# A change to a kernel

A Trainium2 kernel in raw Bass. Each change is traced through the code before it is run; then its result is given, and at the end why.

## The inputs

The reference program's inputs, by name, type and shape:

~~~text
x: float32 [4, 512, 128]
ctx_1024: float32 [4, 77, 128]
mask_1xSxS2_ff0: float32 [1, 512, 77]
L0_attn_wq: float32 [128, 128]
L0_attn_bq: float32 [128]
L0_attn_wk: float32 [128, 128]
L0_attn_bk: float32 [128]
L0_attn_wv: float32 [128, 128]
L0_attn_bv: float32 [128]
L0_attn_wo: float32 [128, 128]
L0_attn_bo: float32 [128]
L0_xattn_Wq: float32 [128, 128]
L0_xattn_bq: float32 [128]
L0_xattn_Wk: float32 [128, 128]
L0_xattn_bk: float32 [128]
L0_xattn_Wv: float32 [128, 128]
L0_xattn_bv: float32 [128]
L0_xattn_Wo: float32 [128, 128]
L0_xattn_bo: float32 [128]
L0_ffn_gate_w: float32 [128, 8]
L0_ffn_gate_b: float32 [8]
L0_ffn_w1: float32 [8, 128, 1024]
L0_ffn_b1: float32 [8, 1024]
L0_ffn_w2: float32 [8, 512, 128]
L0_ffn_b2: float32 [8, 128]
L1_attn_wq: float32 [128, 128]
L1_attn_bq: float32 [128]
L1_attn_wk: float32 [128, 128]
L1_attn_bk: float32 [128]
L1_attn_wv: float32 [128, 128]
L1_attn_bv: float32 [128]
L1_attn_wo: float32 [128, 128]
L1_attn_bo: float32 [128]
L1_xattn_kernel_q: float32 [128, 128]
L1_xattn_bias_q: float32 [128]
L1_xattn_kernel_k: float32 [128, 128]
L1_xattn_bias_k: float32 [128]
L1_xattn_kernel_v: float32 [128, 128]
L1_xattn_bias_v: float32 [128]
L1_ffn_w1: float32 [512, 128]
L1_ffn_conv_w: float32 [512, 1, 3]
L1_ffn_conv_b: float32 [512]
L1_ffn_w2: float32 [128, 512]
~~~

## The kernel

This version passes the check below. Parts that the changes do not touch are left out, as marked.

~~~python
from contextlib import ExitStack
import math
import numpy as np
import concourse.bass as bass
from concourse import mybir
from concourse.alu_op_type import AluOpType as ALU
ACT = mybir.ActivationFunctionType
AX = mybir.AxisListType
F32 = mybir.dt.float32
BF16 = mybir.dt.bfloat16
I32 = mybir.dt.int32
U32 = mybir.dt.uint32
P = 128
NB, S, D = 4, 512, 128
QT = S // P
NT = NB * QT
# ... lines 17 to 29 left out
MT = 2 * NT + NE
BUSY_TILES = MT - 1
ROW = D + 2
REGION = NT * P + 2 * P
# ... lines 34 to 53 left out
        self.name, self.ln, self.order, self.keys, self.causal = name, ln, order, keys, causal
# ... lines 55 to 70 left out
A0, X0, A1 = Attention("A0", 0, 0, S, True), Attention("X0", 1, 1, SC, False), Attention("A1", 3, 2, S, False)
# ... lines 72 to 74 left out
        self.ln = ln
M0, X1, F1 = Layer(2), Layer(4), Layer(5)
LAST_NORMS = ((X1, 0), (F1, 0), (X1, 1), (F1, 1), (X1, 2), (X1, 3), (F1, 2), (F1, 3))
def norm_number(ln, b):
    return 4 * ln + b if ln < X1.ln else 4 * X1.ln + [(a.ln, k) for a, k in LAST_NORMS].index((ln, b))
def norm_ahead(ln, b, apart):
    n = norm_number(ln, b)
# ... lines 82 to 84 left out
LAST_F1 = [norm_number(F1.ln, b) for b in range(NB)]
# ... lines 86 to 169 left out
def build(nc, d, out):
    es = ExitStack()
    with es:
# ... lines 173 to 185 left out
        xs = sb("x_sb", [P, NT, D])
# ... lines 187 to 193 left out
        ident = sb("ident", [P, P])
# ... lines 195 to 200 left out
        routed_rows = sb("routed_rows", [P, NT, ROW])
        vraw = routed_rows[:].rearrange("p t d -> p (t d)")[:, 0:NT * D].rearrange("p (t d) -> p t d", t=NT)
# ... lines 203 to 215 left out
        for a in ATTS:
            wts[a.name] = {k: sb(f"{a.name}_{k}", [P, D]) for k in ("wq", "wk", "wv", "wo")}
            wts[a.name] |= {k: sb(f"{a.name}_{k}", [P, 1]) for k in ("bq", "bk", "bv")}
# ... lines 219 to 234 left out
        before = sb("before", [P, P], BF16)
        iota_e = sb("iota_e", [P, NE])
        iota_t = sb("iota_t", [P, MT])
        region_at, token_at, dead_at = sb("region_at", [P, NE]), sb("token_at", [P, NT]), sb("dead_at", [P, MT])
# ... lines 239 to 243 left out
        top_v = sb("top_v", [P, NT, 2])
        picked = sb("picked", [P, 2, NT, NE])
        routed = sb("routed", [P, NT, NE], BF16)
        small = {k: sb(f"moe_{k}", [P, NE]) for k in ("count", "tiles", "cum")}
        routed_sum = sb("routed_sum", [P, NB, NE], BF16)
        place = sb("place", [P, NT, NE])
        place_of = sb("place_of", [P, 2, NT, NE])
        place_f = sb("place_f", [P, 2, NT])
        place_u = sb("place_u", [P, 2, NT], U32)
# ... lines 253 to 257 left out
        gate = sb("gate", [P, 2, NT])
        gate_t = sb("gate_t", [P, 2, NT])
# ... lines 260 to 290 left out
        bank_pv = ps("bank_pv", [P, S])
        scr_xn = nc.dram_tensor("routed_tokens", [DEAD + 2 * P, ROW], F32).ap()
        scr_y = nc.dram_tensor("expert_outputs", [DUMP + 2 * NT * P, D], F32).ap()
# ... lines 294 to 300 left out
        s_stat, s_aggr, s_var, s_rstd = sem("s_stat"), sem("s_aggr"), sem("s_var"), sem("s_rstd")
# ... lines 302 to 317 left out
        def moments_dve(e, ln, b):
            n = norm_number(ln, b)
# ... lines 320 to 325 left out
            for j in range(QT):
                e.bn_stats(stats[:, j, :], tile_of(4 * b + j)).then_inc(s_stat, 1)
            e.wait_ge(s_stat, QT * (n + 1))
# ... lines 329 to 335 left out
        def normalise(e, ln, b):
            n, ahead = norm_number(ln, b), norm_ahead(ln, b, 1)
# ... lines 338 to 346 left out
        def norm_pool(e, ln, b):
            e.wait_ge(s_var, norm_number(ln, b) + 1)
# ... lines 349 to 380 left out
        def norm_pe(e, ln, b):
            n = norm_number(ln, b)
# ... lines 383 to 387 left out
            for j in range(QT):
                i = e.transpose(bank[:, j * P:(j + 1) * P], normal(ln, b)[:, j, :], ident[:])
            i.then_inc(is_filled(("normed", n)), 1)
            turned_at[n] = filled(("normed", n))
        def norm_act(e, ln, b):
            n = norm_number(ln, b)
# ... lines 394 to 402 left out
        def turned_x(e, ln, b):
            n = norm_number(ln, b)
# ... lines 405 to 549 left out
        def pv_pe(e, g, kt):
# ... lines 551 to 560 left out
            for h in range(HG):
                mm = e.matmul(bank_pv[VW * h:VW * (h + 1), q0:S], vsl[0:a.kp, slot, kt, h, :],
# ... lines 563 to 567 left out
        def pv_out_act(e, g):
# ... lines 569 to 571 left out
            e.copy(oT[:, g % 2], bank_pv[:]).then_inc(s["pv_out"], 1)
        def finish_pe(e, g):
            e.wait_ge(s["pv_out"], g + 1)
            bank = take_bank(e, ("finish", g), out=1)
            for j in range(QT):
                i = e.transpose(bank[:, j * P:(j + 1) * P], oT[:, g % 2, j * P:(j + 1) * P], ident[:])
# ... lines 578 to 591 left out
        def merge_pe(e, a, b):
# ... lines 593 to 596 left out
            for j in range(QT):
                i = e.transpose(bank[:, j * P:(j + 1) * P], otok[:, b % 2, j, :], ident[:])
# ... lines 599 to 1003 left out
        def stage0_pe(e, b):
            x, w = turned_x(e, 0, b), wts["A0"]
            for i, t in enumerate((w["wq"], wsw[0], w["wk"], wsw[1])):
                wait(e, s["up_dve"], 4 * (b - 1) + i + 1)
                e.matmul(up_banks[i], t[:], x, start=True, stop=True).then_inc(s["up_in"], 1)
            wait(e, s["up_act"], b)
            for j in range(QT):
                i = e.matmul(bank_pv[:, j * D:(j + 1) * D], x[:, j * P:(j + 1) * P], w["wv"][:], start=True, stop=True)
            i.then_inc(s["up_in"], 1)
            xnT_free[b] = (s["up_in"], 5 * (b + 1))
        def stage0_dve(e, b):
            for z in range(2):
                e.wait_ge(s["up_in"], 5 * b + 2 * z + 1)
                wait(e, s["roped"], 2 * (b - 1) + z + 1)
                e.scalar_tensor_tensor(probs[:, 0, z], up_banks[2 * z], wts["A0"]["bk" if z else "bq"][:], cos_sin[:, 0],
                                       ALU.add, ALU.mult).then_inc(s["up_dve"], 1)
                e.wait_ge(s["up_in"], 5 * b + 2 * z + 2)
                e.scalar_tensor_tensor(probs[:, 0, 2 + z], up_banks[2 * z + 1], bsw[z][:], cos_sin[:, 1],
                                       ALU.add, ALU.mult).then_inc(s["up_dve"], 1)
        def rest0_dve(e, b):
            for z in range(2):
                n = 2 * b + z
                e.wait_ge(s["part1"], n + 1)
                wait(e, s["part3"], n - 1)
                e.tensor_tensor(rest[:, z], roped(z), parts[:, z, 0], ALU.subtract).then_inc(s["rest"], 1)
        def roped_pool(e, b):
            for z in range(2):
                e.wait_ge(s["up_dve"], 4 * b + 2 * z + 2)
                wait(e, s["rest"], 2 * (b - 1) + z + 1)
                e.tensor_tensor(roped(z), probs[:, 0, z], probs[:, 0, 2 + z], ALU.add).then_inc(s["roped"], 1)
        def part3_pool(e, b):
            for z in range(2):
                e.wait_ge(s["part2"], 2 * b + z + 1)
                wait(e, s["stacked_k" if z else "stacked_q"], 16 * RUNS * b)
                e.tensor_tensor(parts[:, z, 2], rest[:, z], parts[:, z, 1], ALU.subtract).then_inc(s["part3"], 1)
        def stage0_act(e, b):
            e.wait_ge(s["up_in"], 5 * (b + 1))
            e.copy(vraw[:, QT * b:QT * (b + 1)].rearrange("p q d -> p (q d)"), bank_pv[:]).then_inc(s["up_act"], 1)
            for z in range(2):
                e.wait_ge(s["roped"], 2 * b + z + 1)
                wait(e, s["stacked_k" if z else "stacked_q"], 16 * RUNS * b)
                e.copy(parts[:, z, 0], roped(z)).then_inc(s["part1"], 1)
            for z in range(2):
                e.wait_ge(s["rest"], 2 * b + z + 1)
                e.copy(parts[:, z, 1], rest[:, z]).then_inc(s["part2"], 1)
        def stage1_pe(e, b):
            x, w = turned_x(e, A1.ln, b), wts["A1"]
            for i, t in enumerate((w["wq"], w["wk"])):
                if b:
                    e.wait_ge(s["up_act"], NB + 3 * (b - 1) + i + 1)
                e.matmul(up_banks[2 * i], t[:], x, start=True, stop=True).then_inc(s["up_in"], 1)
            if b:
                e.wait_ge(s["up_act"], NB + 3 * b)
            for j in range(QT):
                i = e.matmul(bank_pv[:, j * D:(j + 1) * D], x[:, j * P:(j + 1) * P], w["wv"][:], start=True, stop=True)
            i.then_inc(s["up_in"], 1)
            xnT_free[4 * A1.ln + b] = (s["up_in"], 5 * NB + 3 * (b + 1))
        def stage1_act(e, b):
            for z in range(2):
                e.wait_ge(s["up_in"], 5 * NB + 3 * b + z + 1)
                e.wait_ge(s["stacked_k" if z else "stacked_q"], stacked_by(A1, b, z) - 16 * RUNS)
                bias = wts["A1"]["bk" if z else "bq"][:]
                e.activation(parts[:, z, 0], up_banks[2 * z], ACT.Identity, bias=bias).then_inc(s["part1"], 1)
                e.wait_ge(s["rest"], qf_read_by(A1, b, z))
                e.activation(qf[:, z], up_banks[2 * z], ACT.Identity, bias=bias).then_inc(s["up_act"], 1)
            e.wait_ge(s["up_in"], 5 * NB + 3 * (b + 1))
            e.copy(vraw[:, QT * b:QT * (b + 1)].rearrange("p q d -> p (q d)"), bank_pv[:]).then_inc(s["up_act"], 1)
            for z in range(2):
                e.wait_ge(s["rest"], split_number(A1, b, z) + 1)
                e.copy(parts[:, z, 1], rest[:, z]).then_inc(s["part2"], 1)
        def split1_dve(e, b):
            for z in range(2):
                e.wait_ge(s["part1"], split_number(A1, b, z) + 1)
                e.wait_ge(s["up_act"], NB + 3 * b + z + 1)
                if b:
                    e.wait_ge(s["part3"], split_number(A1, b - 1, z) + 1)
                e.tensor_tensor(rest[:, z], qf[:, z], parts[:, z, 0], ALU.subtract).then_inc(s["rest"], 1)
            for z in range(2):
                e.wait_ge(s["part2"], split_number(A1, b, z) + 1)
                e.tensor_tensor(parts[:, z, 2], rest[:, z], parts[:, z, 1], ALU.subtract).then_inc(s["part3"], 1)
        def all_maxima_pe(e, g):
            for k in range(len(layer(g).items)):
                max_pe(e, g, k)
# ... lines 1087 to 1094 stand in the diff
            norm_pe(e, 0, 2)
            stage0_pe(e, 1)
            norm_pe(e, 0, 3)
            stage0_pe(e, 2)
            all_maxima_pe(e, 0)
            stage0_pe(e, 3)
            turn_pe(e, 0)
            all_maxima_pe(e, 1)
            e.wait_ge(s["rest"], 2 * NB)
            e.wait_ge(s["up_act"], NB)
            e.wait_ge(s_out_w, 16 * len(out_loads))
            e.wait_ge(s_soon, 16 * len(soon))
            for g in STREAMS[0]:
                unit_pe(e, g)
            end_pe(e, STREAMS[0][-1])
        def first_stream_dve(e):
            moments_dve(e, 0, 0)
            normalise(e, 0, 0)
            moments_dve(e, 0, 1)
            normalise(e, 0, 1)
            e.wait_ge(s_w, 16 * len(loads))
            stage0_dve(e, 0)
            moments_dve(e, 0, 2)
            rest0_dve(e, 0)
            normalise(e, 0, 2)
            stage0_dve(e, 1)
            moments_dve(e, 0, 3)
            rest0_dve(e, 1)
            normalise(e, 0, 3)
            stage0_dve(e, 2)
            rest0_dve(e, 2)
            all_maxima_dve(e, 0)
            stage0_dve(e, 3)
            turn_dve(e, 0)
            rest0_dve(e, 3)
            all_maxima_dve(e, 1)
            for g in STREAMS[0]:
                unit_dve(e, g)
            end_dve(e, STREAMS[0][-1])
        def first_stream_act(e):
            norm_act(e, 0, 0)
            norm_act(e, 0, 1)
            stage0_act(e, 0)
            norm_act(e, 0, 2)
            stage0_act(e, 1)
            norm_act(e, 0, 3)
            stage0_act(e, 2)
            stage0_act(e, 3)
            for g in STREAMS[0]:
                unit_act(e, g)
            end_act(e, STREAMS[0][-1])
        def first_stream_pool(e):
            norm_pool(e, 0, 0)
            norm_pool(e, 0, 1)
            e.memset(vsl[:], 0.0).then_inc(s_padded, 1)
            e.wait_ge(s_padded, 1)
            e.memset(vsl[:, :, :, :, HD:HD + 1], 1.0).then_inc(s_padded, 1)
            e.wait_ge(s_padded, 2)
            for b in range(NB):
                roped_pool(e, b)
                if b + 2 < NB:
                    norm_pool(e, 0, b + 2)
                part3_pool(e, b)
                bias_pool(e, A0, b)
                if b == 0:
                    values_pool(e, 0)
                if b == 2:
                    neg_of(e, 0)
            neg_of(e, 1)
            for g in STREAMS[0]:
                unit_pool(e, g)
            norm_pool(e, M0.ln, 2)
            for t in range(QT, QT + 2):
                scatter_pool(e, t)
            norm_pool(e, M0.ln, 3)
            for t in range(QT + 2, NT):
                scatter_pool(e, t)
        def first_stream_sp(e):
            for b in range(NB):
                if b == NB - 1:
                    shift_sp(e, 0)
                for z in range(2):
                    stack_dma(e, A0, b, z)
                if b == 0:
                    e.wait_ge(s_filled0, 16 * len(fills_of(A0)))
                    for g in range(UNITS):
                        load_sp(e, g)
# ... lines 1182 to 1187 stand in the diff
            stage1_pe(e, 1)
            all_maxima_pe(e, 32)
            turn_pe(e, 32)
            norm_pe(e, A1.ln, 2)
            for k in range(len(A1.items) // 2):
                max_pe(e, 33, k)
            e.wait_ge(s["up_act"], NB + 6)
            away[3] = 0
            for g in STREAMS[1]:
                unit_pe(e, g)
            last_layers_pe(e)
        def second_stream_dve(e):
            combine_dve(e, 2, 0)
            moments_dve(e, A1.ln, 0)
            normalise(e, A1.ln, 0)
            split1_dve(e, 0)
            combine_dve(e, 2, 1)
            moments_dve(e, A1.ln, 1)
            normalise(e, A1.ln, 1)
            combine_dve(e, 2, 2)
            moments_dve(e, A1.ln, 2)
            all_maxima_dve(e, 32)
            turn_dve(e, 32)
            split1_dve(e, 1)
            normalise(e, A1.ln, 2)
            for k in range(len(A1.items) // 2):
                max_dve(e, 33, k)
            for g in STREAMS[1]:
                unit_dve(e, g)
            last_layers_dve(e)
        def second_stream_act(e):
            norm_act(e, A1.ln, 0)
            stage1_act(e, 0)
            stack_dma(e, A1, 0, 1)
            norm_act(e, A1.ln, 1)
            stage1_act(e, 1)
            norm_act(e, A1.ln, 2)
            for g in STREAMS[1]:
                unit_act(e, g)
            last_layers_act(e)
        def second_stream_pool(e):
            norm_pool(e, A1.ln, 0)
            norm_pool(e, A1.ln, 1)
            norm_pool(e, A1.ln, 2)
            values_pool(e, 32)
            neg_of(e, 32)
            bias_pool(e, A1, 0)
            bias_pool(e, A1, 1)
            bias_pool(e, A1, 2)
            for end in (0, S + 1):
                i = e.memset(f_xT[:, :, end:end + 1], 0.0)
            i.then_inc(f["ends"], 1)
            for g in STREAMS[1]:
                unit_pool(e, g)
            last_layers_pool(e)
        def second_stream_sp(e):
            fetch_sp(e)
            stack_dma(e, A1, 0, 0)
            for g in range(32, 36):
                load_sp(e, g)
            shift_sp(e, 32)
            for z in range(2):
                stack_dma(e, A1, 1, z)
            for g in STREAMS[1]:
                unit_sp(e, g)
        m = {n: sem(f"M0_{n}") for n in """logits top top_at top_f picked routed sum_in
            place placed zero_at zeros tokens floor cum tile_le tile_held tile_f tile_at tile_row tile_e y_at
            diff expo plus recip gates zeroed scattered xT xT_out gated_half gated plain_half plain silu act actT actT_out y_in y_out
            weighed""".split()}
        m |= {n: [sem(f"M0_{n}{i}") for i in range(2)] for n in ("tile_in", "stored")}
        m["got"] = [sem(f"M0_got{i}") for i in range(NB)]
        def gate_pe(e, b):
            x, key = turned_x(e, M0.ln, b), ("gate", b)
            if b == 0:
                e.wait_ge(s_later, 16 * len(later))
            bank = take_bank(e, key, out=10 if short[0] else 0)
            for j in range(QT):
                i = e.matmul(bank[:, j * NE:(j + 1) * NE], x[:, j * P:(j + 1) * P], gate_w[:], start=True, stop=True)
            i.then_inc(is_filled(key), 1)
            xnT_free[norm_number(M0.ln, b)] = filled(key)
# ... lines 1268 to 1413 left out
                    gated(t + 1, ex)
                if t + 2 < BUSY_TILES:
                    turned(t + 2)
                if t + 1 < BUSY_TILES:
                    product(t + 1, ex)
                output(t, ex)
            e.wait_ge(m["gates"], 1)
        def codes(e):
            return [e.value_load(tile_e[0:1, c:c + 1], min_val=0, max_val=NE ** (CODED + 1) - 1) for c in range(MT // CODED)]
        def experts(code, t):
            return {t + n: (code[t // CODED] >> (3 * n)) & (NE - 1) for n in range(CODED)}
        def combine_dve(e, ln, b):
            e.wait_ge(m["got"][b], 16)
            for k in range(2):
                for j in range(QT):
                    xj = x_tile(4 * b + j).rearrange("p o d -> p (o d)")
                    if k:
                        e.wait_ge(m["weighed"], 2 * QT * b + j + 1)
                    e.scalar_tensor_tensor(xj, got[:, bass.ds(4 * b + j, 1), k].rearrange("p o d -> p (o d)"),
                                           gate[:, k, bass.ds(4 * b + j, 1)], xj, ALU.mult, ALU.add).then_inc(m["weighed"], 1)
            e.wait_ge(m["weighed"], 2 * QT * (b + 1))
            e.sem_inc(x_done["M0"], 1)
        act = oT[:, 0]
        actT = okT
        silu = probs[:, 0, 0:2]
        y_sb = probs[:, 0, 2:4, 0:D]
        x_in = probs[:, 1, 0:2, 0:ROW]
        x_inT = probs[:, 1, 2:4, 0:P]
        got = w12[:, 0:4].rearrange("p a n -> p (a n)").rearrange("p (t k d) -> p t k d", t=NT, k=2)
        hid = [(bank_max[0], bank_max[1]), (bank_st[1], bank_st[2])]
        y_bank = bank_st[0]
        t_bank = bank_st[3]
        def scatter_pool(e, t):
            b = t // QT
            if t % QT == 0:
                tiles = slice(QT * b, QT * (b + 1))
                e.wait_ge(m["placed"], b + 1)
                e.tensor_copy(routed_rows[:, tiles, D], token_at[:, tiles]).then_inc(m["tokens"], 1)
                e.wait_ge(m["tokens"], b + 1)
            for k in range(2):
                e.indirect_dma_start(scr_xn, bass.IndirectOffsetOnAxis(ap=place_u[:, k, t:t + 1], axis=0),
                                     routed_rows[:, t, :], None).then_inc(m["scattered"], 16)
        def pads_pool(e):
            e.wait_ge(s["stacked_q"], stacked_by(X0, NB - 1, 0))
            e.wait_ge(s["stacked_k"], stacked_by(X0, NB - 1, 1))
            e.memset(pads, 0.0).then_inc(m["zeroed"], 1)
            e.wait_ge(m["zeroed"], 1)
            e.iota(pads[:, :, D], pattern=[[2, PADS]], base=0, channel_multiplier=0, allow_small_or_imprecise_dtypes=True)                .then_inc(m["zeroed"], 1)
        def moe_pool(e, ln):
            for t in range(BUSY_TILES):
                e.wait_ge(m["y_at"], t + 1)
                e.wait_ge(m["y_out"], FREE + t + 1)
                e.indirect_dma_start(scr_y, bass.IndirectOffsetOnAxis(ap=y_at[:, t:t + 1], axis=0),
                                     y_sb[:, t % 2], None).then_inc(m["stored"][t % 2], 16)
        def moe_pe(e, ln):
            weights_pe(e)
            e.wait_ge(m["tile_e"], CODED + 2)
            code = codes(e)
            def turn(t):
                e.wait_ge(m["tile_in"][t % 2], 16 * (t // 2 + 1))
                wait(e, m["xT_out"], t)
                e.transpose(bank_misc[:, 0:P], x_in[:, t % 2, 0:D], ident[:]).then_inc(m["xT"], 1)
            def hidden(t, ex, z):
                if z == 1:
                    e.wait_ge(m["xT_out"], t + 1)
                    wait(e, m["act"], t - 1)
                e.matmul(hid[t % 2][z], x_inT[:, t % 2],
                         w1[:, bass.ds(ex[t], 1), z * FF:(z + 1) * FF].rearrange("p o n -> p (o n)"),
                         start=True, stop=True).then_inc(m["gated_half" if z else "plain_half"], 1)
            def turn_act(t):
                e.wait_ge(m["act"], t + 1)
                wait(e, m["actT_out"], t)
                for c in range(FC):
                    mm = e.transpose(t_bank[:, c * P:(c + 1) * P], act[:, c * P:(c + 1) * P], ident[:])
                mm.then_inc(m["actT"], 1)
            def output(t, ex):
                e.wait_ge(m["actT_out"], t + 1)
                e.wait_ge(m["y_out"], FREE + t)
                for c in range(FC):
                    mm = e.matmul(y_bank[:, 0:D], actT[:, c * P:(c + 1) * P],
# ... lines 1494 to 1499 stand in the diff
            for z in (1, 0):
                hidden(0, ex, z)
            for t in range(BUSY_TILES):
                if t + 1 < BUSY_TILES:
                    if t + 1 not in ex:
                        ex |= experts(code, t + 1)
                    hidden(t + 1, ex, 1)
                turn_act(t)
                if t + 2 < BUSY_TILES:
                    turn(t + 2)
                if t + 1 < BUSY_TILES:
                    hidden(t + 1, ex, 0)
                output(t, ex)
        def moe_act(e, ln):
            e.wait_ge(m["diff"], 1)
            e.activation(gate_t[:, 1], gate_t[:, 0], ACT.Exp).then_inc(m["expo"], 1)
            def gate_part(t):
                e.wait_ge(m["gated"], t + 1)
                e.activation(silu[:, t % 2], silu[:, t % 2], ACT.Silu).then_inc(m["silu"], 1)
            def turned_act(t):
                e.wait_ge(m["actT"], t + 1)
                e.copy(actT[:], t_bank).then_inc(m["actT_out"], 1)
            gate_part(0)
            for t in range(BUSY_TILES):
                turned_act(t)
                if t + 1 < BUSY_TILES:
                    gate_part(t + 1)
        def moe_sp(e):
            e.wait_ge(s["scores"], exps_at(2 * UN))
            e.dma_start(b1_plain, halves[:, :, 0].to_broadcast([P, NE, FF])).then_inc(s_biases, 16)
            e.dma_start(b2, d["M0_b2"].rearrange("o (e d) -> o e d", e=NE).to_broadcast([P, NE, D])).then_inc(s_biases, 16)
            e.wait_ge(m["zeroed"], 2)
            e.dma_start(scr_xn[DEAD:DEAD + 2 * P, :].rearrange("(n p) d -> p n d", p=P), pads[:, NE:PADS])                .then_inc(s_zero, 16)
            e.wait_ge(m["zero_at"], 1)
            for n in range(NE):
                row = e.value_load(zero_row[0:1, n:n + 1], min_val=0, max_val=DEAD - P)
                e.dma_start(scr_xn[bass.ds(row, P), :], pads[:, n]).then_inc(m["zeros"], 16)
            e.wait_ge(s_zero, 16)
            e.wait_ge(m["zeros"], 16 * NE)
            e.wait_ge(m["tile_row"], 1)
            e.wait_ge(m["scattered"], 16 * 2 * NT)
            for t in range(BUSY_TILES):
                row = e.value_load(tile_row[0:1, t:t + 1], min_val=0, max_val=DEAD + P)
                if t > 1:
                    e.wait_ge(m["xT"], t - 1)
                    e.wait_ge(m["y_at"], t - 1)
                e.dma_start(x_in[:, t % 2], scr_xn[bass.ds(row, P), :]).then_inc(m["tile_in"][t % 2], 16)
        def fetch_sp(e):
            for k in range(2):
                e.wait_ge(m["stored"][k], 16 * len(range(k, BUSY_TILES, 2)))
            for b in range(NB):
                e.dma_start(got[:, QT * b:QT * (b + 1)], scr_y[DUMP + 2 * S * b:DUMP + 2 * S * (b + 1), :]
                            .rearrange("(j p k) d -> p j k d", p=P, k=2)).then_inc(m["got"][b], 16)
        c = {n: sem(f"X1_{n}") for n in "neg shifted probs sum_in sums".split()}
        def cross_k_pe(e):
            bank = take_bank(e, "cross_k", out=4)
            e.matmul(bank[:, 0:NB * SC], xw["wk"][:], ctxT[:], start=True, stop=True).then_inc(is_filled("cross_k"), 1)
        def cross_k_act(e):
            e.wait_ge(*filled("cross_k"))
            e.activation(x_kT[:], bank_of("cross_k")[:, 0:NB * SC], ACT.Identity, bias=xb_["bk"][:])\
                .then_inc(is_emptied("cross_k"), 1)
        def cross_v_pe(e):
            bank = take_bank(e, "cross_v", out=3)
            for b in range(NB):
                i = e.matmul(bank[0:SC, b * D:(b + 1) * D], ctxT[:, b * SC:(b + 1) * SC], xw["wv"][:], start=True, stop=True)
            i.then_inc(is_filled("cross_v"), 1)
        def cross_v_dve(e):
            e.wait_ge(*filled("cross_v"))
            e.tensor_tensor(x_v[:], bank_of("cross_v")[0:SC].rearrange("p (b d) -> p b d", b=NB),
                            x_bv[0:SC].unsqueeze(1).to_broadcast([SC, NB, D]), ALU.add).then_inc(is_emptied("cross_v"), 1)
        def cross_q_pe(e, b):
            x = turned_x(e, X1.ln, b)
            key = ("cross_q", b)
            bank = take_bank(e, key, out=4)
            e.matmul(bank[:], xw["wq"][:], x, start=True, stop=True).then_inc(is_filled(key), 1)
            xnT_free[norm_number(X1.ln, b)] = filled(key)
        def cross_q_act(e, b):
            e.wait_ge(*filled(("cross_q", b)))
            if b:
                e.wait_ge(*filled(("cross_score", b - 1)))
# ... lines 1580 to 1615 left out
        def cross_turn_pe(e, b):
# ... lines 1617 to 1619 left out
            for j in range(QT):
                i = e.transpose(bank[0:SC, j * P:(j + 1) * P], x_p[:, j], ident[:])
# ... lines 1622 to 1674 left out
        def scales_dve(e, b):
            e.wait_ge(s_xn, norm_number(F1.ln, b) + 1)
# ... lines 1677 to 1693 left out
        f_tb = bank_pv[:].bitcast(BF16)
        def conv_pe(e, t):
            b, j = t // QT, t % QT
            e.wait_ge(*emptied(("normed", norm_number(F1.ln, b))))
# ... lines 1698 to 1753 left out
        def last_layers_pe(e):
# ... lines 1755 to 1768 left out
            for t in range(NT):
# ... lines 1770 to 1783 left out
                if t + 3 < NT:
                    conv_pe(e, t + 3)
                out_pe(e, t)
        def last_layers_act(e):
# ... lines 1788 to 1795 left out
            for t in range(NT):
                turned_h_act(e, t)
                if t + 1 < NT:
# ... lines 1799 to 1812 left out
                if t + 3 < NT:
                    silu_act(e, t + 3)
        def last_layers_dve(e):
# ... lines 1816 to 1823 left out
            for t in range(NT):
                if t == 6:
                    moments_dve(e, F1.ln, 3)
                if t + 2 < NT:
# ... lines 1828 to 1851 left out
        for _, _, n in part_srcs:
# ... lines 1853 to 1864 left out
        def parts_in_dma(e):
            for (src, _, n), o in zip(part_srcs, at):
                e.dma_start(bias_in[:, o:o + n // P], src.rearrange("o (p c) -> (o p) c", p=P)).then_inc(s_pin, 16)
        def parts_out_sp(e):
            e.wait_ge(s_p, 5)
            e.wait_ge(s_padb, 1)
            for (_, dst, n), o in zip(part_srcs, at):
# ... lines 1872 to 1877 left out
        def loads_of(a, names):
            return [(wts[a.name][k][:], d[f"{a.name}_{k}"]) for k in names]
# ... lines 1880 to 1909 left out
        def _(e):
# ... lines 1911 to 1915 left out
        def _(e):
# ... lines 1917 to 1920 left out
            e.dma_start(xs[:, QT:NT], tokens[:, QT:NT]).then_inc(s_x, 16)
# ... lines 1922 to 1935 left out
        def _(e):
# ... lines 1937 to 1947 left out
            e.iota(token_at[:], pattern=[[2 * P, NT]], base=DUMP, channel_multiplier=2, allow_small_or_imprecise_dtypes=True)
            e.iota(iota_t[:], pattern=[[1, MT]], base=0, channel_multiplier=0, allow_small_or_imprecise_dtypes=True)
            e.memset(ident[:], 1.0).then_inc(s_const, 1)
            e.wait_ge(s_const, 1)
            e.affine_select(out=ident[:], in_=ident[:], compare_op=ALU.is_equal, fill=0.0, base=0,
# ... lines 1953 to 1969 left out
            e.tensor_copy(identb[:], ident[:]).then_inc(s_const, 1)
# ... lines 1971 to 1974 left out
        def _(e):
# ... lines 1976 to 1981 left out
        def _(e):
# ... lines 1983 to 1985 left out
def lay_out(i):
# ... lines 1987 to 1989 left out
    o = {"x": np.asarray(i["x"]).reshape(NT * P, D), "ctxT": t(np.asarray(i["ctx_1024"]).reshape(NB * SC, D)),
# ... lines 1991 to 2003 left out
    which = (np.arange(D) % HD) // 2
# ... lines 2005 to 2014 left out
def kernel(**inputs):
# ... lines 2016 to 2020 left out
    out = nc.dram_tensor("out", (NT * P, D), F32, kind="ExternalOutput").ap()
# ... lines 2022 to 2024 left out
~~~

## The check

Each version is built for the chip and then run in the instruction-level simulator with its race detector on. The run must end, and the outputs must be finite and agree with the reference within bounds. A version can fail by a data race, a semaphore race, a deadlock, NaN or inf, wrong values, a read of memory that it has not written, or a refusal by the build. The simulator fills memory that was never written with NaN and refuses most reads of bytes that still belong to an earlier tile.

## Change 1, to the kernel above

~~~diff
--- before.py
+++ after.py
@@ -1087,8 +1087,12 @@
         def all_maxima_dve(e, g):
             for k in range(len(layer(g).items)):
                 max_dve(e, g, k)
+        def dense_pe(e, n):
+            for _ in range(n):
+                e.matmul(bank_pv[:, 0:P], ident[:], ident[:], start=True, stop=True)
         def first_stream_pe(e):
             norm_pe(e, 0, 0)
+            dense_pe(e, 11)
             norm_pe(e, 0, 1)
             e.wait_ge(s_w, 16 * len(loads))
             stage0_pe(e, 0)
@@ -1182,6 +1186,8 @@
             for g in STREAMS[0]:
                 unit_sp(e, g)
         def second_stream_pe(e):
+            e.wait_ge(s_stat, QT * norm_number(A1.ln, 0) + 1)
+            dense_pe(e, 8)
             norm_pe(e, A1.ln, 0)
             stage1_pe(e, 0)
             norm_pe(e, A1.ln, 1)
@@ -1494,6 +1500,7 @@
                                   w2[:, bass.ds(ex[t], 1), c, :].rearrange("p o n -> p (o n)"), start=(c == 0), stop=(c == FC - 1))
                 mm.then_inc(m["y_in"], 1)
             e.wait_ge(s_experts, 16 * W_PIECES)
+            dense_pe(e, 32)
             for t in range(2):
                 turn(t)
             ex = experts(code, 0)
~~~

### Trace

1. Hunks.
   - Hunk 1 adds `dense_pe(e, n)`: n fp32 matmuls, `ident[:]` as both operands, into `bank_pv[:, 0:P]`, `start=True, stop=True`, no increment. It is called with 11 between `norm_pe(e, 0, 0)` and `norm_pe(e, 0, 1)`.
   - Hunk 2 adds at the head of `second_stream_pe` a wait on `s_stat` for `QT * norm_number(A1.ln, 0) + 1`, then 8 matmuls.
   - Hunk 3 adds 32 matmuls in `moe_pe` after the `s_experts` wait and before `turn(0)`.

2. Operand legality. `ident` is `[P, P]`, fp32 by the default of `sb` as its transpose uses suggest, so contraction is 128, the output has 128 partitions and 128 fp32 columns, or 512 bytes of a 2 KiB bank. Output to PSUM and operands from SBUF are what the Trainium skill's PSUM page allows TensorE. `dense_pe` is a nested function in `build` and sees `bank_pv` and `ident`. No memory is added.

3. Who writes `ident` before the first dense matmul? Pool does `e.memset(ident[:], 1.0)` and then `affine_select`. The PE queue has already run `norm_pe(e, 0, 0)`, whose `e.transpose(..., ident[:])` reads the same bytes. Its waits (383 to 387) are left out, but the dense matmuls follow that read on the same queue and inherit any wait made there. No printed line rewrites `ident` after its construction.

4. Does site 1 destroy anything in `bank_pv`? The first printed write is in `stage0_pe(0)`, `bank_pv[:, j * D:(j + 1) * D]`, after the 11 matmuls on the same queue; `wait(e, s["up_act"], b)` with b=0 demands nothing. Its four matmuls j=0..3 rewrite all 512 columns before `up_in` reaches 5, and ACT copies only after `e.wait_ge(s["up_in"], 5 * (b + 1))`. TensorE matmuls start and complete in program order, per the Trainium skill's TensorE page, so dense values cannot land later.

5. Could `norm_pe(0, 0)` hold its transposes in `bank_pv` while ACT still reads them? `take_bank` is left out. `stage0_pe(0)` writes `bank_pv` after `turned_x(e, 0, b)`, which concerns norm 0, so that line alone does not exclude norm 0 from the bank. It does argue against norm 1, which is still unreleased there. The printed lines name no alias of `bank_pv` in this phase; the question remains a residual risk.

6. Site 3. The queue order is `weights_pe`, `e.wait_ge(m["tile_e"], CODED + 2)`, `codes`, the `s_experts` wait, then 32 matmuls. Is the last attention read of `bank_pv` over? It is the ACT `e.copy(oT[:, g % 2], bank_pv[:]).then_inc(s["pv_out"], 1)`, and `finish_pe` does `e.wait_ge(s["pv_out"], g + 1)` on PE for each g, so the reader is ordered by PE itself. Gate results, whichever bank they use, feed the routing that yields `tile_e`, so they are consumed too. MoE tiles use `bank_max`, `bank_st` and `bank_misc`: `hid`, `y_bank`, `t_bank` and the `turn` target. None is `bank_pv`, so tiles 0, a middle one and `BUSY_TILES - 1` are untouched.

7. Site 2 value. `norm_number(3, 0)` is 12, since 3 is below X1.ln=4; the threshold is 4*12+1 = 49. `moments_dve` gives four increments per norm and waits for `QT * (n + 1)`: norms 0 to 11 give 48, and the first `bn_stats` of norm 12 gives 49. All printed increments come from DVE's one queue, with 48 waited for before norm 12 can start, so only that increment meets 49. Four quick increments pass 49 to 52 and `wait_ge` still holds.

8. Can that wait hang? DVE reaches it through `combine_dve(e, 2, 0)`, needing `m["got"][0]`, which SP issues in `fetch_sp` after `m["stored"]`. Those depend on MoE output matmuls, which precede `second_stream_pe` on PE. Nothing there needs the second stream's PE work. No cycle.

9. Site 2 bank. `stage1_pe(0)` writes `bank_pv` with no `if b` wait, so it is free on PE's side apart from norm 12's own result, which is taken after the dense matmuls. The later ACT copy waits on `up_in` for 5*4+3 = 23. The bank's earlier readers were closed in step 6.

10. Could the bits upset `pv_pe` accumulation? `start=True` clears bits over the whole bank and sets columns 0 to 127. The stage matmuls that follow, each a start of its own, rewrite all four column blocks and clear the whole bank's bits again before any attention unit in either stream, so `pv_pe` begins from the bit state it already met. Site 3 is followed by `stage1_pe` too.

11. Counts. `dense_pe` increments nothing, so `up_in`, `pv_out` and `y_in` totals stay as before, and the later waits match them.

12. Weighing. No fault is found. The riskiest access is the MoE dense write to `bank_pv`, closed by `e.wait_ge(s["pv_out"], g + 1)` in `finish_pe` together with the `tile_e` wait. The unseen bank chosen for norm 0 leaves a small chance of a race. The forecast is a pass.

Verdict before the run: it passes the check (chance of passing: 90 in 100).

### Result

The version passed the check. It also gave the right result on a Trainium2 chip.

## Why change 1 passed

A near version failed with a semaphore race:

~~~text
SemaphoreRace: PE (I-3071) waits for semaphore $191 M0_scattered >= 448, which can be met by Pool (I-9523) (incremented it to 16), Pool (I-9526) (incremented it to 32), Pool (I-9532) (incremented it to 48), Pool (I-9535) (incremented it to 64), Pool (I-9541) (incremented it to 80), Pool (I-9544) (incremented it to 96), Pool (I-9547) (incremented it to 112), Pool (I-9550) (incremented it to 128), Pool (I-9558) (incremented it to 144), Pool (I-9561) (incremented it to 160), Pool (I-9564) (incremented it to 176), Pool (I-9567) (incremented it to 192), Pool (I-9572) (incremented it to 208), Pool (I-9575) (incremented it to 224), Pool (I-9578) (incremented it to 240), Pool (I-9581) (incremented i [cut]
~~~

From that version to this one:

~~~diff
--- before.py
+++ after.py
@@ -1501,6 +1501,5 @@
                 mm.then_inc(m["y_in"], 1)
             e.wait_ge(s_experts, 16 * W_PIECES)
-            e.wait_ge(m["scattered"], 16 * (2 * NT - 4))
-            dense_pe(e, 16)
+            dense_pe(e, 32)
             for t in range(2):
                 turn(t)
~~~

The new synchronisation is `e.wait_ge(s_stat, QT * norm_number(A1.ln, 0) + 1)`, a threshold of 4·12+1 = 49. The printed increments of `s_stat` come from `bn_stats` on DVE, one each, and `e.wait_ge(s_stat, QT * (n + 1))` holds DVE at 48 after norm 11, so only norm 12's first `bn_stats` can make 49.

The near version put `e.wait_ge(m["scattered"], 16 * (2 * NT - 4))` before the dense block, which is 16·28 = 448. The scatters total 16·2·16 = 512, and nothing printed in `scatter_pool` waits for one to finish before the next. The message lists many Pool DMA increments that can meet 448. The skill's DMA page says why: up to 16 engines finish independently, so a later DMA's increments can fill the count of an unfinished one. The passing version drops that wait. The remaining printed wait, `e.wait_ge(m["scattered"], 16 * 2 * NT)` in `moe_sp`, asks for all 512 and so leaves no choice of increments.

The dense matmuls have no increment and write `bank_pv`. Printed later producers rewrite all four column blocks on the same PE queue. For the MoE site, the last copy out is covered by `e.wait_ge(s["pv_out"], g + 1)`.

The trace in hindsight. The forecast was right. Step 7 decided it by testing whether 49 can be met by more than one increment; steps 4, 6 and 9 closed the bank accesses. Step 3 rested on left-out waits in `norm_pe`, step 5 on the left-out `take_bank`, steps 6 and 8 on calls of `finish_pe` and `moe_pe` that are not printed, and step 7 on the left-out calls for the middle norms. The pass settles the doubt of step 5 about norm 0's bank for the simulator, and the chip run gave the right result. It does not reveal which bank `take_bank` picked.

To carry over: when a wait is added to time filler work, check whether its threshold is the full count or can be met only by fixed increments: one below the total of several DMAs in flight on one semaphore that nothing orders is a race, while one step above a count already waited for on a single in-order compute queue is not.
